# ScalarE order at the attention-to-FFN handover, and accumulation flags on the FFN's PE transposes

A Trainium2 kernel in raw Bass, reviewed for correctness before it was run.

## The reference

~~~python
import numpy as np
import jax
import jax.numpy as jnp
def _softmax(x, axis=-1):
    return jax.nn.softmax(x, axis=axis)
def _gelu(x):
    return jax.nn.gelu(x, approximate=True)
def _silu(x):
    return jax.nn.silu(x)
def _sigmoid(x):
    return jax.nn.sigmoid(x)
def _layernorm(x, axis=-1, eps=1e-05):
    m = jnp.mean(x, axis=axis, keepdims=True)
    v = jnp.var(x, axis=axis, keepdims=True)
    return (x - m) / jnp.sqrt(v + eps)
def _scatter_add(tgt, idx, src, axis=0):
    return tgt.at[idx].add(src)
def _segment_sum(src, seg, n):
    return jax.ops.segment_sum(src, seg, n)
kernel_name = 'mk_xattn_ffn_d1_seqx_r4_0f6ec2'
def setup_inputs(seed: int=0):
    np.random.seed(seed)
    _w = jnp.asarray
    def _rec_inputs():
        import jax
        import jax.numpy as jnp
        _rk = jax.random.key(seed)
        x = -0.0002928 + 1 * jax.random.normal(jax.random.fold_in(_rk, 1), (16, 256, 256), jnp.float32)
        _lenS = 256 - jax.random.randint(jax.random.fold_in(_rk, 7), (16,), 0, max(1, 256 // 4) + 1, jnp.int32)
        _lenS2 = 256 - jax.random.randint(jax.random.fold_in(_rk, 8), (16,), 0, max(1, 256 // 4) + 1, jnp.int32)
        _ctx_1024P = jax.random.normal(jax.random.fold_in(_rk, 11), (16, 16, 256), jnp.float32)
        _ctx_1024c = jax.random.dirichlet(jax.random.fold_in(_rk, 511), 0.3 * jnp.ones((16,), jnp.float32), (16, 256))
        _ctx_1024t = jnp.einsum('bsk,bkd->bsd', _ctx_1024c, _ctx_1024P)
        _ctx_1024t = _ctx_1024t * jax.lax.rsqrt(jnp.mean(jnp.square(_ctx_1024t)) + 1e-12) * 0.953939
        ctx_1024 = -1.39393e-06 + 0.999914 * (_ctx_1024t + 0.3 * jax.random.normal(jax.random.fold_in(_rk, 611), (16, 256, 256), jnp.float32))
        return (x, ctx_1024)
    x, ctx_1024 = _rec_inputs()
    def _L0_xattn_setup():
        import jax, jax.numpy as jnp
        import numpy as np
        D_MODEL = 256
        N_HEADS = 16
        D_K = D_MODEL // N_HEADS
        key = jax.random.key(seed)
        kq, kk, kv = jax.random.split(key, 3)
        shape = (2, 512, D_MODEL)
        return {'Q': jax.random.normal(kq, shape, dtype=jnp.float32), 'K': jax.random.normal(kk, shape, dtype=jnp.float32), 'V': jax.random.normal(kv, shape, dtype=jnp.float32)}
    _L0_xattn_all = _L0_xattn_setup()
    _L0_xattn_in = {k: v for k, v in _L0_xattn_all.items() if k in ()}
    del _L0_xattn_all
    def _L0_ffn_setup():
        import jax, jax.numpy as jnp
        import numpy as np
        BLOCK = 16
        _GRID = jnp.array([0.0, 0.5, 1.0, 1.5, 2.0, 3.0, 4.0, 6.0], dtype=jnp.float32)
        _MID = jnp.array([0.25, 0.75, 1.25, 1.75, 2.5, 3.5, 5.0], dtype=jnp.float32)
        def fp4_quant_dequant(x):
            shape = x.shape
            xb = x.reshape(shape[:-1] + (shape[-1] // BLOCK, BLOCK))
            scale = jnp.max(jnp.abs(xb), axis=-1, keepdims=True) / 6.0
            scale = jnp.maximum(scale, jnp.float32(1e-12))
            xn = xb / scale
            idx = jnp.searchsorted(_MID, jnp.abs(xn))
            q = _GRID[idx] * jnp.sign(xn) * scale
            return q.reshape(shape)
        def fp4_linear(x, w):
            xq = fp4_quant_dequant(x)
            wq = fp4_quant_dequant(w)
            return jnp.einsum('bsk,nk->bsn', xq, wq)
        key = jax.random.key(seed)
        k1, k2, k3, k4 = jax.random.split(key, 4)
        H, I = (256, 704)
        x = jax.random.normal(k1, (4, 1024, H), dtype=jnp.float32)
        w_gate = jax.random.normal(k2, (I, H), dtype=jnp.float32) * 0.02
        w_up = jax.random.normal(k3, (I, H), dtype=jnp.float32) * 0.02
        w_down = jax.random.normal(k4, (H, I), dtype=jnp.float32) * 0.02
        return {'x': x, 'w_gate': w_gate, 'w_up': w_up, 'w_down': w_down}
    _L0_ffn_all = _L0_ffn_setup()
    _L0_ffn_in = {k: v for k, v in _L0_ffn_all.items() if k in ('w_gate', 'w_up', 'w_down')}
    del _L0_ffn_all
    return {'x': x, 'ctx_1024': ctx_1024, 'L0_ffn_w_gate': _L0_ffn_in['w_gate'], 'L0_ffn_w_up': _L0_ffn_in['w_up'], 'L0_ffn_w_down': _L0_ffn_in['w_down']}
def reference(x, ctx_1024, L0_ffn_w_gate, L0_ffn_w_up, L0_ffn_w_down):
    import jax
    import jax.numpy as jnp
    def _L0_xattn_ref(Q, K, V):
        import jax, jax.numpy as jnp
        import numpy as np
        D_MODEL = 256
        N_HEADS = 16
        D_K = D_MODEL // N_HEADS
        B, S, _ = Q.shape
        q = Q.reshape(B, S, N_HEADS, D_K).transpose(0, 2, 1, 3)
        k = K.reshape(B, S, N_HEADS, D_K).transpose(0, 2, 1, 3)
        v = V.reshape(B, S, N_HEADS, D_K).transpose(0, 2, 1, 3)
        scale = 1.0 / np.sqrt(D_K).astype(np.float32)
        scores = jnp.einsum('bhqd,bhkd->bhqk', q, k) * scale
        attn = jax.nn.softmax(scores, axis=-1)
        out = jnp.einsum('bhqk,bhkd->bhqd', attn, v)
        return out.transpose(0, 2, 1, 3).reshape(B, S, D_MODEL)
    def _L0_ffn_ref(x, w_gate, w_up, w_down):
        import jax, jax.numpy as jnp
        import numpy as np
        BLOCK = 16
        _GRID = jnp.array([0.0, 0.5, 1.0, 1.5, 2.0, 3.0, 4.0, 6.0], dtype=jnp.float32)
        _MID = jnp.array([0.25, 0.75, 1.25, 1.75, 2.5, 3.5, 5.0], dtype=jnp.float32)
        def fp4_quant_dequant(x):
            shape = x.shape
            xb = x.reshape(shape[:-1] + (shape[-1] // BLOCK, BLOCK))
            scale = jnp.max(jnp.abs(xb), axis=-1, keepdims=True) / 6.0
            scale = jnp.maximum(scale, jnp.float32(1e-12))
            xn = xb / scale
            idx = jnp.searchsorted(_MID, jnp.abs(xn))
            q = _GRID[idx] * jnp.sign(xn) * scale
            return q.reshape(shape)
        def fp4_linear(x, w):
            xq = fp4_quant_dequant(x)
            wq = fp4_quant_dequant(w)
            return jnp.einsum('bsk,nk->bsn', xq, wq)
        gate = fp4_linear(x, w_gate)
        y = fp4_linear(x, w_up)
        h = jax.nn.silu(gate) * y
        return fp4_linear(h, w_down)
    x = x + _L0_xattn_ref(_layernorm(x, axis=-1), ctx_1024, ctx_1024)
    x = x + _L0_ffn_ref(_layernorm(x, axis=-1), L0_ffn_w_gate, L0_ffn_w_up, L0_ffn_w_down)
    return x
_drawn_inputs = setup_inputs
def setup_inputs(seed=0):
    import zlib
    import numpy as np
    out = dict(_drawn_inputs(seed))
    spreads = {}
    factors = {}
    for name, (base, spread) in spreads.items():
        noise = np.random.default_rng([zlib.crc32(name.encode()), seed]).standard_normal(out[name].shape)
        drawn = base * np.exp(spread * noise) if base else spread * noise
        out[name] = jnp.asarray(drawn.astype(out[name].dtype))
    for name, factor in factors.items():
        out[name] = (out[name] * factor).astype(out[name].dtype)
    return out
~~~

## The kernel before

This version deadlocked:

~~~text
DeadlockException: Deadlock detected!
simulate(): machine quiescent with 44 timeline(s) still parked — deadlock:
  core 0 I-1044: parked on SemWait { wait: SyncWait { sync_type: semaphore, id: 157, ant_name: Some("xc_ready"), wait_mode: sem_ge_imm, wait_value: Some(2), wait_reg: None }, receive_overhead_ns: 35 }
  core 0 I-1046: parked on DeviceAcquire { device: Engine { engine: Pool, component: WAIT_STAGE }, role: OTHER, parts: DeviceParts { mask: 65535, mode: 0 } }
  core 0 I-1048: parked on DeviceAcquire { device: Engine { engine: Pool, component: WAIT_STAGE }, role: OTHER, parts: DeviceParts { mask: 65535, mode: 0 } }
  core 0 I-1934: parked on SemWait { wait: SyncWait { sync_type: semaphore, id: 132, ant_name: Some("pv_done"), wait_mode: sem_ge_imm, wait_value: Some(64), wait_reg: None }, receive_overhead_ns: 8 }
  core 0 I-1936: parked on DeviceAcquire { device: Engine { engine: Activation, component: WAIT_STAGE }, role: OTHER, parts: DeviceParts { mask: 65535, mode: 0 } }
  core 0 I-3184: parked on SemWait { wait: SyncWait { sync_type: semaphore, id: 152, ant_name: Some("x_abs"), wait_mode: sem_ge_imm, wait_value: Some(2), wait_reg: None }, receive_overhead_ns: 7 }
  core 0 I-3186: parked on DeviceAcquire { device: Engine { engine: DVE, component: WAIT_STAGE }, role: OTHER, parts: DeviceParts { mask: 65535, mode: 0 } }
  core 0 I-3188: parked on DeviceAcquire { device: Engine { engine: DVE, component: WAIT_STAGE }, role: OTHER, parts: DeviceParts { mask: 65535, mode: 0 } }
[cut]
~~~

Parts that the change does not touch are left out, as marked.

~~~python
import concourse.bass as bass
from concourse import mybir
from contextlib import ExitStack
fp32 = mybir.dt.float32
bf16 = mybir.dt.bfloat16
fp32r = mybir.dt.float32r
ALU = mybir.AluOpType
ACT = mybir.ActivationFunctionType
AX = mybir.AxisListType
B, S, D = 16, 256, 256
H, DK = 16, 16
QT = S // 128
FI = 704
BLK = 16
TILES = B * QT
NT = 6
FH = FI // 2
HG = 4
NG = H // HG
EPS = 1e-5
PROD = 6 * DK
MAGIC, ONE, UP, TINY = 2.0 ** 22, 1 + 2.0 ** -21, 1 + 2.0 ** -23, 1e-12
WCOLS = 3 * NT * D
WS = WCOLS // B
LOTS = 8 + NT
ROWS = PROD + 2
RING = 4
CONSTS = 8
AHEAD = 24
LEAD = 3
class Step:
    def __init__(self, first, count, period, i=None):
        self.first, self.count, self.period, self.i = first, count, period, i
    def item(self, off):
        t = self.first + off
        return t if self.i is None else self.i * self.period + t
    def times(self, off, per, more=0):
        t = max(per * (self.first + off) + more, 0)
        return t if self.i is None else self.i * (self.period * per) + t
    def turn(self, off, ring, per=1):
        t = per * ((self.first + off) // ring + 1)
        return t if self.i is None else self.i * (self.period // ring * per) + t
    def slot(self, off, ring):
        return (self.first + off) % ring
    def has(self, off):
        return 0 <= self.first + off < self.count
def steps(eng, body, begin, start, turns, period, end, count):
    for t in range(begin, start):
        body(Step(t, count, period))
    with eng.Fori(0, turns) as i:
        for c in range(period):
            body(Step(start + c, count, period, i))
    for t in range(start + turns * period, end):
        body(Step(t, count, period))
def attention_steps(eng, body, start=1):
    steps(eng, body, -LEAD, start, (B - LEAD - 1) // RING, RING, B - 1, B)
def ffn_steps(eng, body):
    steps(eng, body, 0, 5, (TILES - 8) // 2, 2, TILES + 3, TILES)
def program(nc, x, ctx_in, wg_in, wu_in, wd_in, out):
    x_d = x.rearrange("b (q p) c -> p (b q) c", p=128)
# ... lines 61 to 63 left out
    with es:
        def sb(name, shape, dt=fp32):
            return es.enter_context(nc.sbuf_tensor(name, shape, dt))
        def pb(name, shape, dt=fp32):
            return es.enter_context(nc.psum_tensor(name, shape, dt))
        def sem(name):
            return es.enter_context(nc.semaphore(name))
        X1 = sb("X1", [128, TILES * D])
        W = sb("W", [128, WCOLS])
        WN = [W[:, m * NT * D:(m + 1) * NT * D].rearrange("p (r c) -> p r c", c=D) for m in range(2)]
        WD = W[:, 2 * NT * D:].rearrange("p (r c) -> p r c", r=2)
        WC = sb("WC", [128, WS])
        wmax, winv = sb("wmax", [128, WS // BLK]), sb("winv", [128, WS // BLK])
        wscale = [sb(f"wscale{r}", [128, WS // BLK]) for r in range(2)]
        ident, identb = sb("ident", [128, 128]), sb("identb", [128, 128], bf16)
        below = sb("below", [128, 1])
        mhalf, ones = sb("mhalf", [128, QT]), sb("ones", [128, (ROWS - PROD) * H * S // 128], bf16)
        C = [sb(f"C{r}", [128, QT, D]) for r in range(RING)]
        negident = sb("negident", [128, 128], fp32r)
        stage = es.enter_context(ExitStack())
        def sa(name, shape, dt=fp32):
            return stage.enter_context(nc.sbuf_tensor(name, shape, dt))
        KB = [sa(f"KB{r}", [128, 3, QT, 2, DK, H // 2], bf16) for r in range(2)]
        QB = [sa(f"QB{r}", [128, 3, QT, 2, DK, H // 2], bf16) for r in range(2)]
        KP = [sa(f"KP{r}", [128, 3, 512], bf16) for r in range(2)]
        QP = [sa(f"QP{r}", [128, 3, 512], bf16) for r in range(2)]
        KS, QS = [None] * RING, [None] * RING
# ... lines 91 to 93 left out
        WH = [sa(f"WH{m}", [128, 2, FI], fp32r) for m in range(2)]
        WL = [sa(f"WL{m}", [128, 2, FI], fp32r) for m in range(2)]
        WDH, WDL = (sa(f"WD{n}", [128, NT, D], fp32r) for n in "HL")
        XH, XL = ([sa(f"X{n}{r}", [128, 2, 128], fp32r) for r in range(2)] for n in "HL")
        XN, XC, XQ = ([sa(f"{n}{r}", [128, D]) for r in range(2)] for n in ("XN", "XC", "XQ"))
        HN, HC = ([sa(f"{n}{r}", [128, FI]) for r in range(2)] for n in ("HN", "HC"))
        SG = [sa(f"SG{r}", [128, FH]) for r in range(2)]
        HQ = [sa(f"HQ{r}", [128, NT * 128]) for r in range(2)]
        HH, HL = ([sa(f"H{n}{r}", [128, NT, 128], fp32r) for r in range(2)] for n in "HL")
        OB = [sa(f"OB{r}", [128, D]) for r in range(2)]
        stage.close()
        shared = sb("shared", [128, (8 * 3 * 512 + 2 * RING * H * S) // 2])
        QN = sb("QN", [128, QT, 2, DK, H // 2])
        REST = sb("REST", [128, QT, 2, DK, H // 2])
        VA = [sb(f"VA{r}", [128, QT, H, 32]) for r in range(2)]
        P = [sb(f"P{r}", [128, HG, QT, S]) for r in range(2)]
        OT = [sb(f"OT{r}", [128, NG, S]) for r in range(2)]
# ... lines 111 to 114 left out
        MF = [sb(f"MF{r}", [128, QT, H]) for r in range(2)]
        MP = [sb(f"MP{r}", [128, QT, 2, H], bf16) for r in range(2)]
        MT = [sb(f"MT{r}", [2 * H, S], bf16) for r in range(2)]
# ... lines 118 to 124 left out
        SC = [pb(f"SC{r}", [128, QT, S]) for r in range(3)]
        MX = [pb(f"MX{r}", [128, QT, S]) for r in range(2)]
        PV = pb("PV", [128, 2, S])
        T = pb("T", [128, 2, 512])
        TA, TB = T[:, 0, :], T[:, 1, :]
        TA16, TB16 = TA.bitcast(bf16), TB.bitcast(bf16)
        GP = [MX[0][:, :, :].rearrange("p q s -> p (q s)")[:, 0:FH], SC[0][:, :, :].rearrange("p q s -> p (q s)")[:, 0:FH]]
        UPP = [PV[:, :, :].rearrange("p q s -> p (q s)")[:, 0:FH], SC[1][:, :, :].rearrange("p q s -> p (q s)")[:, 0:FH]]
        DP = SC[2][:, 0, :]
        XP = MX[1][:, 0, :].rearrange("p (k c) -> p k c", k=2)
        HP = T[:, :, :].rearrange("p a (b c) -> p (a b) c", c=128)[:, 0:NT, :]
# ... lines 136 to 167 left out
        def tiles(b):
            return bass.ds(b * (QT * D), QT * D)
        def gate(eng):
            eng.sem_inc(passed, 1)
        def by_parity(cols):
            return cols.rearrange("p (a e d) -> p e d a", e=2, d=DK)
        def tile(t):
            return X1[:, bass.ds(t * D, D)]
        def blocks(z):
            return z.rearrange("p (b k) -> p b k", k=BLK)
        def each(z):
            return z.unsqueeze(2).to_broadcast([128, z.shape[1], BLK])
        lots = []
        for m in range(2):
# ... lines 182 to 189 left out
        def w_bank(n):
            return MX[n % 2][:, :, :].rearrange("p q s -> p (q s)")
        def wslice(st, off):
            return W[:, bass.ds(st.item(off) * WS, WS)]
        @block.sync
        def _(sp):
            def load(b, r):
                sp.dma_start(X1[:, tiles(b)].rearrange("p (q c) -> p q c", q=QT),
                             x_d[:, bass.ds(b * QT, QT), :]).then_inc(loaded[r], 16)
                sp.dma_start(C[r][:, :, :], c_d[:, bass.ds(b * QT, QT), :]).then_inc(loaded[r], 16)
            def stack(dst, parts, order, r):
                for j, p in enumerate(order):
                    sp.dma_start(dst[DK * j:DK * (j + 1), :, :].rearrange("d h t -> d (h t)"),
                                 parts[:, p, :]).then_inc(stacked[r], 16)
            load(0, 0)
# ... lines 205 to 217 left out
            def attention_step(st):
                if st.first >= 0 and st.has(RING):
                    sp.wait_ge(v_ready, st.times(0, 1, 1))
                    gate(sp)
# ... lines 222 to 239 left out
            def r_q(st):
                return st.slot(LEAD, RING)
            def ffn_step(st):
                if st.has(-3):
                    r = st.slot(-3, 2)
# ... lines 245 to 249 left out
            for t in (-3, -2):
                ffn_step(Step(t, TILES, 2))
            attention_step(Step(B - 1, B, RING))
            ffn_step(Step(-1, TILES, 2))
            attention_step(Step(B, B, RING))
            ffn_steps(sp, ffn_step)
            for r in range(2):
                sp.wait_ge(stored[r], 16 * (TILES // 2))
        @block.gpsimd
        def _(pool):
# ... lines 260 to 264 left out
            pool.wait_ge(w_zeroed, 4)
            nc.gpsimd.memset(ident[:, :], 0.0).then_inc(consts, 1)
            nc.gpsimd.memset(identb[:, :], 0.0).then_inc(consts, 1)
            pool.wait_ge(consts, 2)
            for m in (ident, identb):
                nc.gpsimd.affine_select(out=m[:, :], in_=m[:, :], compare_op=ALU.not_equal, fill=1.0,
                                        base=0, pattern=[[-1, 128]], channel_multiplier=1).then_inc(consts, 1)
            nc.gpsimd.memset(below[:, :], -MAGIC * ONE).then_inc(consts, 1)
            nc.gpsimd.memset(mhalf[:, :], -0.5).then_inc(consts, 1)
            for r, first in enumerate((sc_ready, o_tr)):
                nc.gpsimd.memset(VA[r][:, :, :, DK:DK + 1], 1.0).then_inc(first, 1)
            pool.wait_ge(sc_ready, 1)
            pool.wait_ge(o_tr, 1)
# ... lines 278 to 343 left out
            def grid(z, c, sem_, wait_sem, st, off):
# ... lines 345 to 347 left out
                nc.gpsimd.tensor_tensor(z, z, c, ALU.subtract).then_inc(sem_, 1)
            def ffn_step(st):
                if st.has(-1) and st.first < TILES:
                    r = st.slot(-1, 2)
                    grid(HN[r][:, :], HC[r][:, :], h_pool, hc_ready, st, -1)
                if st.has(2):
# ... lines 354 to 356 left out
                    pool.wait_ge(xp_ready, st.times(1, 1))
                    nc.gpsimd.tensor_tensor(blocks(XQ[r][:, :]), blocks(XN[r][:, :]), each(xscale[r][:, :]),
                                            ALU.mult).then_inc(xq_ready, 1)
                if st.has(3):
# ... lines 361 to 364 left out
            for t in (-3, -2):
                ffn_step(Step(t, TILES, 2))
            attention_step(Step(B - 1, B, RING))
            ffn_step(Step(-1, TILES, 2))
            attention_step(Step(B, B, RING))
            pool.wait_ge(sc_ready, B * H + 1)
            for r in range(2):
                nc.gpsimd.memset(HQ[r][:, FI:], 0.0).then_inc(zeroed, 1)
            ffn_steps(pool, ffn_step)
        @block.scalar
        def _(act):
            def part_out(parts, n, tr, out_sem, st):
                rs = st.slot(LEAD - 2, RING)
                act.wait_ge(tr, st.times(LEAD, 2, 1 + n // 2))
                if n == 0 and st.first + LEAD >= 2:
                    act.wait_ge(stacked[rs], st.turn(LEAD - 2, RING, 192))
                nc.scalar.activation(parts[:, n, :], (TA16[:, 0:512], TA16[:, 512:], TB16[:, 0:512])[n],
                                     ACT.Copy).then_inc(out_sem, 1)
            def exp(st, g, j):
                if not st.has(0):
                    return
                h = HG * g + j
                act.wait_ge(sc_ready, st.times(0, H, h + 2))
# ... lines 388 to 397 left out
            def attention_step(st):
                for g in range(NG):
                    for j in range(HG):
# ... lines 401 to 415 left out
                        if (g, j) == (3, 1) and st.has(LEAD):
                            part_out(QP[st.slot(LEAD, 2)], 0, q_tr, q_out, st)
                        if (g, j) == (3, 3) and st.has(LEAD):
                            part_out(QP[st.slot(LEAD, 2)], 1, q_tr, q_out, st)
                        if (g, j) == (3, 3) and st.has(LEAD):
                            part_out(QP[st.slot(LEAD, 2)], 2, q_tr, q_out, st)
                        if st.first == B - 1 and HG * g + j < LOTS:
                            weights_out(HG * g + j)
            def weights_out(n):
                act.wait_ge(w_tr, n + 1)
                dst = lots[n][0][0]
                nc.scalar.activation(dst, w_bank(n)[:, 0:dst.shape[1]], ACT.Copy).then_inc(wh_out, 1)
            def silu(st, a):
                act.wait_ge(gu_ready, st.times(0, 4, 2 * a + 1))
                act.wait_ge(h_done, st.times(-1, 2, a + 1))
                nc.scalar.activation(SG[a][:, :], GP[a], ACT.Silu).then_inc(silu_done, 1)
            def ffn_step(st):
                if st.has(0):
                    silu(st, 0)
                if st.has(-1) and st.first < TILES:
                    r = st.slot(-1, 2)
                    act.wait_ge(h_abs, st.times(-1, 2, 1))
                    nc.scalar.activation(HC[r][:, :], HC[r][:, :], ACT.Relu, bias=below[:, :]).then_inc(h_abs, 1)
                    act.wait_ge(h_abs, st.times(-1, 2, 2))
                    nc.scalar.activation(HC[r][:, :], HC[r][:, :], ACT.Copy, bias=MAGIC * ONE).then_inc(hc_ready, 1)
                if st.has(1):
                    r = st.slot(1, 2)
                    act.wait_ge(xp_ready, st.times(1, 1, 1))
                    act.wait_ge(gu_ready, st.times(0, 4))
                    nc.scalar.activation(XH[r][:, :, :], XP, ACT.Copy).then_inc(xh_ready, 1)
                if st.has(2):
                    r = st.slot(2, 2)
                    act.wait_ge(x_seq, st.times(2, 6, 6))
                    nc.scalar.activation(XC[r][:, :], XN[r][:, :], ACT.Abs, scale=MAGIC).then_inc(x_abs, 1)
                if st.has(1):
                    act.wait_ge(xsub_ready, st.times(1, 1, 1))
                    nc.scalar.activation(XL[st.slot(1, 2)][:, :, :], XP, ACT.Copy).then_inc(xt_ready, 1)
                if st.has(-2):
                    r = st.slot(-2, 2)
                    act.wait_ge(hp_ready, st.times(-2, 1, 1))
                    act.wait_ge(down_ready, st.times(-4, 1, 1))
                    nc.scalar.activation(HH[r][:, :, :], HP, ACT.Copy).then_inc(hh_ready, 1)
                if st.has(0):
                    silu(st, 1)
                if st.has(-2):
                    act.wait_ge(hsub_ready, st.times(-2, 1, 1))
                    nc.scalar.activation(HL[st.slot(-2, 2)][:, :, :], HP, ACT.Copy).then_inc(ht_ready, 1)
                if st.has(0):
                    r = st.slot(0, 2)
                    act.wait_ge(h_seq, st.times(0, 5, 5))
                    nc.scalar.activation(HC[r][:, :], HN[r][:, :], ACT.Abs, scale=MAGIC).then_inc(h_abs, 1)
            attention_steps(act, attention_step)
            for t in (-3, -2):
                ffn_step(Step(t, TILES, 2))
            attention_step(Step(B - 1, B, RING))
            attention_step(Step(B, B, RING))
            ffn_step(Step(-1, TILES, 2))
            ffn_steps(act, ffn_step)
        @block.vector
        def _(dve):
            nc.vector.memset(ones[:, :], 1.0).then_inc(ones_ready, 1)
            dve.wait_ge(consts, CONSTS)
            nc.vector.tensor_scalar(negident[:, :], ident[:, :], -1.0, None, ALU.mult).then_inc(neg_ready, 1)
            def maximum(st, g, j):
                off, h = divmod(HG * g + j + AHEAD, H)
                if not st.has(off):
                    return
                dve.wait_ge(mx_ready, st.times(off, H, h + 1))
                nc.vector.tensor_reduce(MF[st.slot(off, 2)][:, :, h:h + 1], MX[h % 2][:, :, :], AX.X, ALU.max,
                                        negate=True).then_inc(mx_done, 1)
            def statistics(st):
                b, rc = st.item(LEAD), st.slot(LEAD, RING)
                dve.wait_ge(loaded[rc], st.turn(LEAD, RING, 32))
                for q in range(QT):
                    nc.vector.bn_stats(stats[:, q, :], X1[:, bass.ds(b * (QT * D) + q * D, D)]).then_inc(stats_seq, 1)
            def aggregate(st):
                for q in range(QT):
                    dve.wait_ge(stats_seq, st.times(LEAD, 4, 2))
                    gate(dve)
                    nc.vector.bn_aggr(mv[:, q, :], stats[:, q, :]).then_inc(stats_seq, 1)
            def variance(st):
                dve.wait_ge(stats_seq, st.times(LEAD, 4, 4))
                nc.vector.tensor_scalar(ve[st.slot(LEAD, 2)][:, :], mv[:, :, 1], EPS, None, ALU.add).then_inc(ve_ready, 1)
            def normalise(st, q):
                r, b = st.slot(LEAD, 2), st.item(LEAD)
                dve.wait_ge(rstd_ready, st.times(LEAD, 1, 1))
                dve.wait_ge(q_parts, st.times(LEAD, 1))
                nc.vector.tensor_scalar(QN[:, q, :, :, :],
                                        by_parity(X1[:, bass.ds(b * (QT * D) + q * D, D)]),
                                        mv[:, q, 0:1], rstd[r][:, q:q + 1],
                                        ALU.subtract, ALU.mult).then_inc(qn_ready, 1)
            def maxima_high(st):
                r = st.slot(1, 2)
                dve.wait_ge(mx_done, st.times(1, H, H))
                nc.vector.tensor_copy(MP[r][:, :, 0, :], MF[r][:, :, :]).then_inc(m_hi, 1)
            def maxima_low(st):
                r = st.slot(1, 2)
                dve.wait_ge(m_hi, st.times(1, 1, 1))
                nc.vector.tensor_tensor(MP[r][:, :, 1, :], MF[r][:, :, :], MP[r][:, :, 0, :],
                                        ALU.subtract).then_inc(m_parts, 1)
            def maxima_out(st):
                r = st.slot(1, 2)
                dve.wait_ge(m_tr, st.times(1, 1, 1))
                if st.first + 1 >= 2:
                    dve.wait_ge(m_stacked[r], st.turn(-1, 2, 16))
                nc.vector.tensor_copy(MT[r][:, :], TB16[0:2 * H, 0:S]).then_inc(mt_ready, 1)
            heads = TA.rearrange("p (h c) -> p h c", c=32)
            def denominators(st, q):
                dve.wait_ge(o_tr, st.times(-1, 2, q + 2))
                nc.vector.reciprocal(rden[:, :], heads[:, :, DK]).then_inc(o_den, 1)
            def output(st, q):
                dve.wait_ge(x1_ready, st.times(-2, QT, q + 1))
                dve.wait_ge(o_den, st.times(-1, 2, q + 1))
                nc.vector.tensor_tensor(onrm[q][:, :, :], heads[:, :, 0:DK],
                                        rden[:, :].unsqueeze(2).to_broadcast([128, H, DK]),
                                        ALU.mult).then_inc(o_norm, 1)
            def limits(amax, scale, inv, sem_, per, first, st, off):
                dve.wait_ge(sem_, st.times(off, per, first))
                nc.vector.tensor_scalar(scale, amax, 1 / 6, TINY, ALU.mult, ALU.max).then_inc(sem_, 1)
                nc.vector.tensor_scalar(inv, amax, UP / 6, TINY * UP, ALU.mult, ALU.max).then_inc(sem_, 1)
            def invert(inv, sem_, per, first, st, off):
                dve.wait_ge(sem_, st.times(off, per, first + 2))
                nc.vector.reciprocal(inv, inv).then_inc(sem_, 1)
            def scales(amax, scale, inv, sem_, per, first, st, off):
                limits(amax, scale, inv, sem_, per, first, st, off)
                invert(inv, sem_, per, first, st, off)
                dve.wait_ge(sem_, st.times(off, per, first + 3))
            def weight_maxima(st):
                if st.first == -LEAD:
                    dve.wait_ge(w_loaded, 80)
                dve.wait_ge(w_scaled, st.times(LEAD, 1))
                nc.vector.tensor_reduce(wmax[:, :], blocks(wslice(st, LEAD)), AX.X, ALU.max,
                                        apply_absolute_value=True).then_inc(w_seq, 1)
            def weight_limits(st):
                limits(wmax[:, :], wscale[st.slot(LEAD, 2)][:, :], winv[:, :], w_seq, 4, 1, st, LEAD)
# ... lines 551 to 560 left out
            def attention_step(st):
                for g in range(NG):
                    for j in range(HG):
# ... lines 564 to 594 left out
                        if (g, j) == (1, 3) and st.has(LEAD - 1):
                            round_weights(st)
                        if st.first == B - 1 and HG * g + j < LOTS:
                            weights_out(HG * g + j)
            def inner(st, a):
# ... lines 600 to 604 left out
            def result(st):
                r = st.slot(-3, 2)
                dve.wait_ge(down_ready, st.times(-3, 1, 1))
                if st.first - 3 >= 2:
                    dve.wait_ge(stored[r], st.turn(-5, 2, 16))
                nc.vector.tensor_tensor(OB[r][:, :], DP, tile(st.item(-3)), ALU.add).then_inc(out_ready, 1)
            def ffn_step(st):
                r, rs = st.slot(2, 2), st.slot(3, 2)
                if st.has(2):
# ... lines 614 to 617 left out
                if st.has(2):
                    dve.wait_ge(x_seq, st.times(2, 6, 1))
                    nc.vector.tensor_reduce(xmax[r][:, :], blocks(XN[r][:, :]), AX.X, ALU.max,
                                            apply_absolute_value=True).then_inc(x_seq, 1)
                if st.has(3):
                    dve.wait_ge(x1_ready, st.times(3, 1, 1))
# ... lines 624 to 649 left out
                if st.has(0):
                    r = st.slot(0, 2)
                    dve.wait_ge(h_done, st.times(0, 2, 2))
                    nc.vector.tensor_reduce(hmax[r][:, :], blocks(HN[r][:, :]), AX.X, ALU.max,
                                            apply_absolute_value=True).then_inc(h_seq, 1)
                    scales(hmax[r][:, :], hscale[r][:, :], hinv[r][:, :], h_seq, 5, 1, st, 0)
                    nc.vector.tensor_tensor(blocks(HN[r][:, :]), blocks(HN[r][:, :]), each(hinv[r][:, :]),
                                            ALU.mult).then_inc(h_seq, 1)
                if st.first == TILES:
                    r = st.slot(-1, 2)
                    dve.wait_ge(h_abs, st.times(-1, 2, 1))
# ... lines 661 to 665 left out
                if st.has(-1):
                    r = st.slot(-1, 2)
                    dve.wait_ge(h_pool, st.times(-1, 2, 2))
                    dve.wait_ge(hp_ready, st.times(-2, 1))
                    nc.vector.tensor_tensor(blocks(HQ[r][:, 0:FI]), blocks(HN[r][:, :]), each(hscale[r][:, :]),
                                            ALU.mult).then_inc(hq_ready, 1)
            attention_steps(dve, attention_step)
            for t in (-3, -2):
                ffn_step(Step(t, TILES, 2))
            attention_step(Step(B - 1, B, RING))
            ffn_step(Step(-1, TILES, 2))
            attention_step(Step(B, B, RING))
            ffn_steps(dve, ffn_step)
        @block.tensor
        def _(pe):
            def transpose_part(src, n, bank):
                for e in range(2):
                    for q in range(QT):
                        at = 512 * (n % 2) + e * S + q * 128
                        last = nc.tensor.transpose(bank[:, at:at + 128],
                                                   src[:, n, q, e, :, :].rearrange("p d a -> p (d a)"),
                                                   identb[:, :])
                return last
            def keys(st, bank):
                src = KB[st.slot(LEAD, 2)]
                if bank == 0:
                    pe.wait_ge(k_parts, st.times(LEAD, 1, 1))
                    pe.wait_ge(q_out, st.times(LEAD, 3))
                    transpose_part(src, 0, TA16)
                    transpose_part(src, 1, TA16).then_inc(k_tr, 1)
                else:
                    pe.wait_ge(q_out, st.times(LEAD, 3))
                    transpose_part(src, 2, TB16).then_inc(k_tr, 1)
            def queries(st, bank):
                src = QB[st.slot(LEAD, 2)]
                if bank == 0:
                    pe.wait_ge(q_parts, st.times(LEAD, 1, 1))
                    pe.wait_ge(k_out, st.times(LEAD, 3, 3))
                    pe.wait_ge(o_norm, st.times(-1, 2, 2))
                    transpose_part(src, 0, TA16)
                    transpose_part(src, 1, TA16).then_inc(q_tr, 1)
                else:
                    pe.wait_ge(k_out, st.times(LEAD, 3, 3))
                    pe.wait_ge(mt_ready, st.times(1, 1, 1))
                    transpose_part(src, 2, TB16).then_inc(q_tr, 1)
            def maxima(st):
                pe.wait_ge(m_parts, st.times(1, 1, 1))
# ... lines 713 to 717 left out
                for q in range(QT):
                    last = nc.tensor.transpose(TB16[0:2 * H, q * 128:(q + 1) * 128],
                                               MP[st.slot(1, 2)][:, q, :, :].rearrange("p a h -> p (a h)"), identb[:, :])
                last.then_inc(m_tr, 1)
            def outputs(st, q):
                pe.wait_ge(pv_out, st.times(-1, 2, 2))
# ... lines 724 to 728 left out
                for g in range(NG):
                    last = nc.tensor.transpose(TA[:, g * 128:(g + 1) * 128],
                                               OT[st.slot(-1, 2)][:, g, q * 128:(q + 1) * 128], ident[:, :])
                last.then_inc(o_tr, 1)
            def scores(st, g, j):
                if not st.has(0):
                    return
                h, r = HG * g + j, st.slot(0, RING)
                if h == 0:
                    pe.wait_ge(m_stacked[st.slot(0, 2)], st.turn(0, 2, 16))
                pe.wait_ge(exp_done, st.times(0, H, h - 2 if h > 2 else (0, -2, -1)[h]))
                for k in range(QT):
                    last = nc.tensor.matmul(SC[h % 3][:, k, :], KS[r][0:ROWS, h, k * 128:(k + 1) * 128],
                                            QS[r][0:ROWS, h, :], start=True, stop=True)
                last.then_inc(sc_ready, 1)
            def max_scores(st, g, j):
                off, h = divmod(HG * g + j + AHEAD, H)
                if not st.has(off):
                    return
                r = st.slot(off, RING)
                if h == 0:
                    pe.wait_ge(stacked[r], st.turn(off, RING, 192))
                pe.wait_ge(mx_done, st.times(off, H, h - 1))
                for q in range(QT):
                    last = nc.tensor.matmul(MX[h % 2][:, q, :], QS[r][0:PROD, h, q * 128:(q + 1) * 128],
                                            KS[r][0:PROD, h, :], start=True, stop=True)
                last.then_inc(mx_ready, 1)
            def values(st, g, k):
                off, g = (0, g - 1) if g else (-1, NG - 1)
                if not st.has(off):
                    return
                r = st.slot(off, 2)
                if k == 0:
                    pe.wait_ge(exp_done, st.times(off, H, HG * (g + 1)))
                    if g == 0:
                        pe.wait_ge(v_ready, st.times(off, 1, 1))
                    if g % 2 == 0:
                        pe.wait_ge(pv_out, st.times(off, 2, g // 2))
                for j in range(HG):
                    last = nc.tensor.matmul(PV[32 * j:32 * (j + 1), g % 2, :], VA[r][:, k, HG * g + j, :],
                                            P[g % 2][:, j, k, :], start=(k == 0), stop=(k == QT - 1))
                if k == QT - 1:
                    last.then_inc(pv_done, 1)
            def transpose_weights(n):
                if n == 0:
                    pe.wait_ge(w_done, B)
                    pe.wait_ge(mx_done, B * H)
                if n >= 2:
                    pe.wait_ge(w_out, n - 1)
                for j, src in enumerate(lots[n][1]):
                    rows = src.shape[0]
                    last = nc.tensor.transpose(w_bank(n)[:, 128 * j:128 * j + rows], src, ident[0:rows, 0:rows])
                last.then_inc(w_tr, 1)
            def attention_step(st):
                for g in range(NG):
                    for j in range(HG):
                        scores(st, g, j)
                        max_scores(st, g, j)
                        if (g, j) == (1, 1) and st.has(LEAD):
                            keys(st, 0)
                        if (g, j) == (1, 1) and st.has(LEAD):
                            keys(st, 1)
                        if (g, j) == (2, 0) and st.has(-1):
                            outputs(st, 0)
                        if (g, j) == (2, 2) and st.has(1):
                            maxima(st)
                        if (g, j) == (2, 3) and st.has(-1):
                            outputs(st, 1)
                        if (g, j) == (3, 0) and st.has(LEAD):
                            queries(st, 0)
                        if (g, j) == (3, 2) and st.has(LEAD):
                            queries(st, 1)
                        if st.first == B - 1 and HG * g + j < LOTS:
                            transpose_weights(HG * g + j)
                        if j == 1:
                            values(st, g, 0)
                        if j == 3:
                            values(st, g, 1)
            def inner(st, a, m):
                r = st.slot(0, 2)
                if m == 0:
                    if a == 0:
                        pe.wait_ge(xt_ready, st.times(0, 1, 1))
                    pe.wait_ge(h_done, st.times(-1, 2, a + 1))
                terms = [(x, w) for x, w in ((XL[r], WH[m]), (XH[r], WL[m]), (XH[r], WH[m]))]
                for i, (x, w) in enumerate(terms):
                    for k in range(2):
                        last = nc.tensor.matmul((GP, UPP)[m][a], x[:, k, :], w[:, k, a * FH:(a + 1) * FH],
                                                start=(i == 0 and k == 0), stop=(i == 2 and k == 1))
                last.then_inc(gu_ready, 1)
            def low_part(bank, high):
                return nc.tensor.matmul(bank, negident[:, :], high, start=False, stop=True, skip_group_check=True)
            def ffn_step(st):
                if st.has(0):
                    inner(st, 0, 0)
                if st.has(1):
                    r = st.slot(1, 2)
                    pe.wait_ge(xq_ready, st.times(1, 1, 1))
                    pe.wait_ge(xt_ready, st.times(0, 1, 1))
                    for k in range(2):
                        last = nc.tensor.transpose(XP[:, k, :], XQ[r][:, 128 * k:128 * (k + 1)], ident[:, :])
                    last.then_inc(xp_ready, 1)
                if st.has(0):
                    inner(st, 0, 1)
                if st.has(-3):
                    r = st.slot(-3, 2)
                    pe.wait_ge(ht_ready, st.times(-3, 1, 1))
                    pe.wait_ge(out_ready, st.times(-3, 1))
                    terms = [(x, w) for x, w in ((HL[r], WDH), (HH[r], WDL), (HH[r], WDH))]
                    for i, (x, w) in enumerate(terms):
                        for c in range(NT):
                            last = nc.tensor.matmul(DP, x[:, c, :], w[:, c, :], start=(i == 0 and c == 0),
                                                    stop=(i == 2 and c == NT - 1))
                    last.then_inc(down_ready, 1)
                if st.has(0):
                    inner(st, 1, 0)
                if st.has(1):
                    pe.wait_ge(xh_ready, st.times(1, 1, 1))
                    low_part(MX[1][:, 0, :], XH[st.slot(1, 2)][:, :, :].rearrange("p k t -> p (k t)")
                             ).then_inc(xsub_ready, 1)
                if st.has(-2):
                    r = st.slot(-2, 2)
                    pe.wait_ge(hq_ready, st.times(-2, 1, 1))
                    if st.first == 2:
                        pe.wait_ge(zeroed, 2)
                    pe.wait_ge(ht_ready, st.times(-2, 1))
                    for c in range(NT):
                        last = nc.tensor.transpose(HP[:, c, :], HQ[r][:, 128 * c:128 * (c + 1)], ident[:, :])
                    last.then_inc(hp_ready, 1)
                if st.has(0):
                    inner(st, 1, 1)
                if st.has(-2):
                    r = st.slot(-2, 2)
                    pe.wait_ge(hh_ready, st.times(-2, 1, 1))
                    low_part(TA, HH[r][:, 0:4, :].rearrange("p k t -> p (k t)"))
                    low_part(TB[:, 0:256], HH[r][:, 4:6, :].rearrange("p k t -> p (k t)")).then_inc(hsub_ready, 1)
            pe.wait_ge(consts, CONSTS)
            pe.wait_ge(neg_ready, 1)
            pe.wait_ge(ones_out, 16 * RING)
            attention_steps(pe, attention_step)
            for t in (-3, -2):
                ffn_step(Step(t, TILES, 2))
            attention_step(Step(B - 1, B, RING))
            pe.wait_ge(w_out, LOTS)
            ffn_step(Step(-1, TILES, 2))
            attention_step(Step(B, B, RING))
            ffn_steps(pe, ffn_step)
_INS = ["x", "ctx_1024", "L0_ffn_w_gate", "L0_ffn_w_up", "L0_ffn_w_down"]
def kernel(**inputs):
    import numpy as np
    import concourse.bacc as bacc
    from concourse.bass_utils import run_bass_kernel_spmd
    nc = bacc.Bacc("TRN2", target_bir_lowering=False, num_devices=1)
    arrays, args = {}, []
    for name in _INS:
        a = np.ascontiguousarray(inputs[name])
        arrays[f"in_{name}"] = a
        args.append(nc.dram_tensor(f"in_{name}", a.shape, mybir.dt.from_np(a.dtype), kind="ExternalInput").ap())
    args.append(nc.dram_tensor("out_0", (B, S, D), fp32, kind="ExternalOutput").ap())
    program(nc, *args)
    r = run_bass_kernel_spmd(nc, [arrays], core_ids=[0])
    return r.results[0]["out_0"]
~~~

## The change

The kernel runs 16 batches of cross-attention, then an FP4 quantise-dequantise FFN over 32 tiles as a software pipeline on hand-placed semaphores. The change makes ScalarE run `ffn_step(-1)` before the last attention step, in the same order as the other engines. It also replaces the FFN's activation transposes with `flip`, a transposing matmul that sets the start flag only on the first block written to each PSUM bank. The later `low_part` matmul can then add minus the rounded high part onto every transposed block and leave the low part in place.

~~~diff
--- before.py
+++ after.py
@@ -467,10 +467,10 @@
             attention_steps(act, attention_step)
             for t in (-3, -2):
                 ffn_step(Step(t, TILES, 2))
             attention_step(Step(B - 1, B, RING))
+            ffn_step(Step(-1, TILES, 2))
             attention_step(Step(B, B, RING))
-            ffn_step(Step(-1, TILES, 2))
             ffn_steps(act, ffn_step)
         @block.vector
         def _(dve):
             nc.vector.memset(ones[:, :], 1.0).then_inc(ones_ready, 1)
@@ -815,8 +815,11 @@
                     for k in range(2):
                         last = nc.tensor.matmul((GP, UPP)[m][a], x[:, k, :], w[:, k, a * FH:(a + 1) * FH],
                                                 start=(i == 0 and k == 0), stop=(i == 2 and k == 1))
                 last.then_inc(gu_ready, 1)
+            def flip(dst, src, first):
+                return nc.tensor.matmul(dst, src, ident[:, :], start=first, stop=False, is_transpose=True,
+                                        skip_group_check=True)
             def low_part(bank, high):
                 return nc.tensor.matmul(bank, negident[:, :], high, start=False, stop=True, skip_group_check=True)
             def ffn_step(st):
                 if st.has(0):
@@ -825,9 +828,9 @@
                     r = st.slot(1, 2)
                     pe.wait_ge(xq_ready, st.times(1, 1, 1))
                     pe.wait_ge(xt_ready, st.times(0, 1, 1))
                     for k in range(2):
-                        last = nc.tensor.transpose(XP[:, k, :], XQ[r][:, 128 * k:128 * (k + 1)], ident[:, :])
+                        last = flip(XP[:, k, :], XQ[r][:, 128 * k:128 * (k + 1)], k == 0)
                     last.then_inc(xp_ready, 1)
                 if st.has(0):
                     inner(st, 0, 1)
                 if st.has(-3):
@@ -852,9 +855,9 @@
                     if st.first == 2:
                         pe.wait_ge(zeroed, 2)
                     pe.wait_ge(ht_ready, st.times(-2, 1))
                     for c in range(NT):
-                        last = nc.tensor.transpose(HP[:, c, :], HQ[r][:, 128 * c:128 * (c + 1)], ident[:, :])
+                        last = flip(HP[:, c, :], HQ[r][:, 128 * c:128 * (c + 1)], c % 4 == 0)
                     last.then_inc(hp_ready, 1)
                 if st.has(0):
                     inner(st, 1, 1)
                 if st.has(-2):
~~~

## The check

The check is the build for the chip, then a run in the instruction-level simulator with its race detector on. The run must end, and the outputs must be finite and agree with the reference within bounds. The ways it can end:

A. it passes
B. a data race: two accesses to the same memory (SBUF, PSUM or DRAM) that nothing orders, a PSUM bank conflict among them
C. a semaphore race: a wait that different increments can meet, or an increment or clear that is not ordered with a wait and can change what the wait sees
D. deadlock or hang: instructions wait on each other for ever, whether the build finds the cycle, the simulator stops, or the run times out
E. NaN or inf turns up in an output or on the way
F. wrong values: finite, but they differ from the reference by more than the check allows
G. a read of memory that was never written or still holds another tile's data, or an access out of bounds
H. the build refuses the kernel: no space, an operand or instruction that the hardware rules do not allow, or a check of the builder such as low-precision accumulation
I. the chip stops the program with an error

## The review, before the run

**The old cycle.** PE in `ffn_step(-1)` needs `xh_ready` ≥ 1 before `low_part`. ScalarE was already in `attention_step(B)`, waiting for `pv_done` ≥ 64, which PE supplies only in its own later `attention_step(B)`. DVE (`x_abs` ≥ 2) and Pool (`xc_ready` ≥ 2) were stuck behind ScalarE.

With the new order, ScalarE's `ffn_step(-1)` needs three things:
- `xp_ready` ≥ 1, from PE `ffn_step(-1)`, which itself needs only `xq_ready` ≥ 1 from Pool's step -2.
- `x_seq` ≥ 12, from DVE `ffn_step(-1)`, before DVE's `x_abs` wait.
- `xsub_ready` ≥ 1, from PE after `xh_ready`.

None of these needs `attention_step(B)` on any engine. That step differs little from step 15, which already ran.

**FFN steady state, step f.**
- PE: `xt_ready` ≥ f+1 comes from ScalarE step f-1. `xq_ready` ≥ f+2 comes from Pool step f-1. `hq_ready` ≥ f-1 comes from DVE step f-1. `out_ready` ≥ f-3 comes from DVE step f-1.
- ScalarE: `gu_ready` ≥ 4f+1 and 4f+3 match PE's four increments per step. `hp_ready` ≥ f-1 is raised in the same step, before PE needs `hh_ready`.
- Drain: at f=32 ScalarE skips tile 31's Relu and Copy, and DVE has a `st.first == TILES` branch for it. HP for tile 31 runs at f=33 and down at f=34.

No cycle found in the visible lines.

**Written bits.** XP is 256 columns of the single bank `MX[1]`. With a start flag on both transposes, k=1 would clear the bits of k=0, and `low_part` (`start=False`) would overwrite columns 0:128 with -XH.

Now k=0 clears the bank and k=1 finds its bits clear and overwrites, so all 256 columns end with bits set and `low_part` adds. HP blocks 0..3 lie in TA and blocks 4 and 5 in TB, so `c % 4 == 0` starts once per bank.

The Trainium skill's PSUM page says an fp32 transpose does set its bits, unlike 2-byte ones. XQ, HQ, `ident` and the PSUM outputs are all fp32. The operand order (data stationary, identity moving) gives src.T.

**PSUM reuse.**
- XP: the next flip waits for `xt_ready`, after ScalarE's second read. `low_part` waits for `xh_ready`, after the first.
- HP: the same with `ht_ready` and `hh_ready`.
- Banks: GP, UPP, DP, XP and HP use distinct banks.
- Handover: `w_out` ≥ LOTS guards MX. `exp_done` ≥ 256 guards SC. `pv_out` guards PV.

**SBUF overlay.** XH, XL and XC share memory with the attention staging. ScalarE now writes XH, XL and XC[1] earlier, but by then it has finished every exp of batch 15. That implies all scores are done (`sc_ready` = 257), so no KS or QS read remains. VA, P and OT lie outside the shared region.

**Slot reuse.** XH and XL are guarded by `gu_ready` ≥ 4f. HH and HL are guarded by `down_ready` ≥ f-3. XQ is guarded by Pool's `xp_ready` wait.

**Uninitialised reads.** HQ's tail columns 704:768 are zeroed, and PE waits `zeroed` ≥ 2 at f=2.

**Numerics.** The transpose is a pass-through and -1·XH is exact. XQ-XH is exact in fp32, so the high/low split keeps its precision. Rounding at FP4 bin edges is the remaining value risk and is not altered here.

**Least trusted.** `flip` is a transposing matmul with `stop=False`, and with `start=False` on all but the first block of each bank, and ScalarE reads its bank before any stop. `skip_group_check=True` should cover this. A builder rule on transposes, or a simulator that clears bits on every transpose, would break it. The FFN steady state also did not run in the previous version, and some of its waits are not visible.

Chances: A 64%, B 7%, C 3%, D 8%, E 1%, F 9%, G 2%, H 5%, I 1%.

Forecast: A.

## The result

The version passed the check. It also gave the right result on a Trainium2 chip.

## Why

**The handover order.** Take the old code order first. PE ran `attention_step(Step(B - 1, B, RING))`, `pe.wait_ge(w_out, LOTS)`, `ffn_step(Step(-1, TILES, 2))`, then `attention_step(Step(B, B, RING))`. ScalarE ran the last attention step before `ffn_step(-1)`.

The log shows I-1934 parked on `pv_done` ≥ 64 and, next, I-1936 parked for Activation's wait stage, so I-1934 is taken to be ScalarE's. `values` raises `pv_done` once per group, so four times per batch. The 64th increment comes from group 3 of batch 15, which `off, g = (0, g - 1) if g else (-1, NG - 1)` places in PE's step 16.

PE reaches step 16 only after `pe.wait_ge(xh_ready, st.times(1, 1, 1))` in `ffn_step(-1)`, which is `xh_ready` ≥ 1. ScalarE raises `xh_ready` in its own `ffn_step(-1)`, which stood after its `pv_done` wait. PE's park line falls in the cut part of the log, so that half is read from the code.

After the change, the printed waits of ScalarE's `ffn_step(-1)` are `xp_ready` ≥ 1, `gu_ready` ≥ 0, `x_seq` ≥ 12 and `xsub_ready` ≥ 1. PE raises `xp_ready` and `xsub_ready` before its step 16. The run ended, so nothing in the omitted lines closes another cycle.

**The written bits of XP.** `XP` is 256 columns of the one bank `MX[1]`. `low_part` uses `start=False`, so it adds only where the bits are set. The flag `k == 0` clears the bank once; block 1 then overwrites because its bits are clear. By the Trainium skill's page "PSUM — Partial Sum Buffer", a start clears the bits of the whole bank on the written quadrants, and an fp32 transpose sets its own.

A start on both blocks would leave block 0 clear, and `low_part` would overwrite it with -XH. For those 128 channels XL·WH + XH·WL + XH·WH would shrink to XH·WL. This was not run.

**The written bits of HP.** Blocks 0 to 3 fill TA and blocks 4 and 5 lie in TB, so `c % 4 == 0` starts each bank once. With `c == 0` alone, TB would have no start of its own. From the second tile on, blocks 4 and 5 could add onto the low part left there. This was not run.

**Nothing clears a bank between flip and subtraction.** Between the XP flips and their `low_part`, PE writes `PV`, `SC[2]` and `SC[0]`. Between the HP flips and theirs it writes `SC[1]`. None of these is `MX[1]`, TA or TB.

**PSUM reuse.** The next XP flip waits for `xt_ready`, raised by ScalarE's second read. `low_part` waits for `xh_ready` or `hh_ready`, raised by the first read. HP's first use follows the attention outputs in TA: at step 2 `pe.wait_ge(hq_ready, st.times(-2, 1, 1))` asks for 1. DVE raises that in its step 1, after its own `attention_step(Step(B, B, RING))`, where TA is last read.

**Accumulators and SBUF.** PE's step 16 waits for `exp_done` ≥ 256 and `pv_out` ≥ 32 before FFN matmuls reuse SC and PV. The FFN's staged buffers add up to 79,616 bytes per partition, against 90,112 for `shared`.

**What is not settled.** Both edits arrived together. The old order with `flip` would keep the cycle, since `flip` touches no semaphore, but that was not run. The new order with the old `nc.tensor.transpose` calls was not run either, and the flag that call sets is not printed. So the need for `flip` is an inference. Why the staging overlay is free of races rests partly on omitted lines; the passing run answers for them.

## On a chip

Here the chip also gave the right result, so what a simulator pass left open about written bits was answered for this program. The Trainium skill's page "PSUM — Partial Sum Buffer" says the chip keeps those bits per 32-partition quadrant and column; by the code the flips and `low_part` write all 128 partitions, so quadrant rounding cannot matter there. Whether every timing on a chip keeps the order is not shown by one run.

## The review in hindsight

The forecast was right. Two steps decided it. The first listed what ScalarE's moved `ffn_step(-1)` waits for and found that "None of these needs `attention_step(B)` on any engine." The second counted starts per bank: `k == 0` for the single bank of XP, `c % 4 == 0` for the two of HP.

Two places were thinner than they read. "That step differs little from step 15, which already ran" is loose. Step 16 has no scores, maxima, keys or queries, because `st.has(0)` and the later offsets fail. It keeps the tail of `values` and the two `outputs`, and it is the very step in which ScalarE had been parked. Counting that tail would have been the stronger argument.

"HP: the same with `ht_ready` and `hh_ready`" covers only tile after tile. At step 2 the `ht_ready` wait asks for 0. A wait that does separate HP from the last attention read of TA is `hq_ready` ≥ 1 together with DVE's code order, and the review did not name it.

## What to carry to other kernels

When hand-placed steps of two phases are interleaved, write each engine's step order side by side and find, for every wait in the moved step, the producer's place in its own order. When a later matmul accumulates onto fp32 transposed blocks that all write all 128 partitions, count the start flags per 2 KiB bank: one on the first block, none on the others in that bank, and no foreign start in the bank before the accumulation. This count does not carry over to transposes of 1- or 2-byte elements, which clear the bank's bits whatever their flag and were measured to set none on their own outputs. At a handover, check the first trip separately, because a tile-to-tile wait may ask for 0 there and something else, here another semaphore, has to carry the order.
